# A change to a kernel

A Trainium2 kernel in raw Bass. Each change is traced through the code before it is run; then its result is given, and at the end why.

## The inputs

From the reference program:

~~~python
kernel_name = 'mk_xattn_ffn_d1_seqx_r4_7fadb3'
~~~

The reference program's inputs, by name, type and shape:

~~~text
x: float32 [4, 512, 512]
ctx_2048: float32 [4, 512, 512]
itok_BxS_0_1023: int32 [4, 512]
L0_xattn_W_kvc: float32 [512, 128]
L0_xattn_W_dq: float32 [512, 192]
L0_xattn_W_uq: float32 [192, 2048]
L0_xattn_W_qr: float32 [192, 1024]
L0_xattn_W_uk: float32 [128, 2048]
L0_xattn_W_kr: float32 [128, 64]
L0_xattn_W_uv: float32 [128, 2048]
L0_xattn_W_o: float32 [2048, 512]
L0_ffn_gate_w: float32 [2048, 512]
L0_ffn_gate_b: float32 [2048]
L0_ffn_val_w: float32 [2048, 512]
L0_ffn_val_b: float32 [2048]
L0_ffn_out_w: float32 [512, 2048]
L0_ffn_out_b: float32 [512]
~~~

## The kernel

This version passes the check below. Parts that the changes do not touch are left out, as marked.

~~~python
from contextlib import ExitStack
import numpy as np
import concourse.bass as bass
from concourse import mybir
ALU = mybir.AluOpType
ACT = mybir.ActivationFunctionType
AX = mybir.AxisListType
F32 = mybir.dt.float32
BF16 = mybir.dt.bfloat16
F16 = mybir.dt.float16
I32 = mybir.dt.int32
U32 = mybir.dt.uint32
P = 128
BATCH, LQ, LK, DM = 4, 512, 512, 512
H, HD, ROPE, KVC, QC = 16, 128, 64, 128, 192
# ... lines 16 to 21 stand in the diff
MAGIC = 12582912.0
QBIAS = 1536.0
QMAGIC = MAGIC + 26112.0
TOK = BATCH * LQ
T = TOK // P
KD = DM // P
NG = 4
GH = H // NG
FC = 4
FK = HID // P
# ... lines 32 to 36 left out
def wait(eng, sem, value):
    if not (isinstance(value, int) and value <= 0):
        eng.wait_ge(sem, value)
def build(nc, x, ctxT, itok, itokT, cs, cosn, sinn, wkvc, wdq, uqT, ukT, uvT, wo, qr, kr, gate, val, outw,
          gate_b, val_b, out_b, y):
    WMAX = LK // P
    ctx = ExitStack()
    with ctx:
        def sb(name, shape, dt=F32):
            return ctx.enter_context(nc.sbuf_tensor(name, shape, dt))
        def sem(name):
            return ctx.enter_context(nc.semaphore(name))
        bank = [ctx.enter_context(nc.psum_tensor(f"bank{n}", [P, 512], F32)) for n in range(8)]
        ps_s = bank[0:2]
        ps_pt, ps_ol = bank[2:4]
        ps_qa, ps_qb = bank[4:6]
        ps_out, ps_prep = bank[6:8]
# ... lines 54 to 59 left out
        kv_cT = sb("kv_cT", [P, TOK])
        kropeT = sb("kropeT", [P, TOK])
        identf = sb("identf", [P, P])
        identb = sb("identb", [P, P], BF16)
        identh = sb("identh", [P, P], F16)
        ones = sb("ones", [P, P])
        iota = sb("iota", [P, LK], F16)
        mhalf = sb("mhalf", [P, 1])
        rows_of = sb("rows_of", [P, 2])
# ... lines 69 to 85 left out
        off_i = sb("off_i", [P, T], I32)
        flag = sb("flag", [P, 1])
        flag_i = sb("flag_i", [P, 1], I32)
        seg_hi = {1: sb("seg_hi1", [P, T]), WMAX: seg_s}
        seg_lo = {1: sb("seg_lo1", [P, T]), WMAX: sb("seg_lo4", [P, T])}
# ... lines 91 to 126 left out
        qr1 = ph[:, 7168:9216].rearrange("p (s h n) -> p s h n", s=2, h=H // 2)
        qr2h = ph[:, 9216:10240].rearrange("p (h n) -> p h n", h=H // 2)
        qr2l = ph[:, 10240:10752].rearrange("p (h n) -> p h n", h=H // 4)
# ... lines 130 to 140 left out
        qcs = sb("qcs", [P, 3, 2, P], F16)
        csT = sb("csT", [P, 2, P])
        cs_sb = sb("cs_sb", [P, 2 * P])
        win = sb("win", [P, 4 * LK])
# ... lines 145 to 147 left out
        ssq = sums[:, 0:80].rearrange("p (s n c) -> p s n c", s=2, n=5)
# ... lines 149 to 151 left out
        up = sb("up", [P, 5])
        inv = sums[:, 105:110]
        undo = sb("undo", [P, 3])
        def key_windows(W):
            KB, HU = NARROW if W == 1 else P, GH // W
# ... lines 157 to 167 stand in the diff
        carry = sb("carry", [P, 1])
        carry_p = sb("carry_p", [P, 1])
        magic = sb("magic", [P, 3])
        ve = sb("ve", [P, 1])
        rstd = sb("rstd", [P, 1])
        ql = [sb(f"ql{n}", [P, GH, P]) for n in range(2)]
# ... lines 174 to 179 stand in the diff
        pr_all = sb("pr_all", [P, 2, 512])
        pr = [pr_all[:, n, :] for n in range(2)]
        cosn_sb, sinn_sb = pr
        mx4 = [sb(f"mx{n}", [P, GH]) for n in range(2)]
# ... lines 184 to 189 left out
        maskt4 = sb("maskt", [P, LK], BF16)
# ... lines 191 to 194 left out
        names = """const_ld seg_ld ctx_ld0 ctx_ld1 ctx_ld2 ctx_ld3 kvw_ld uw_ld vow_ld x0_ld x_ld qw_ld cs_ld st_ld bias_ld stored
            pool_const zeros sort_step onehot_ready perm_ps idx_ready seg_ready edge_ps
            flag_ready xnT_hi wdq_hi wdq_parts cs_idx y_idx kv_ps kv_ev kr_ps kr_mul kr_ready uqk_ps uqk_ev vo_ps vo_ev
            sc_done pv_done ql_done qr_done op_done xt_done qc_done kt_done
            max_done sub_done sum_done rec_done ol_ready rope_ab out_added win_copied mask_parts
            win_ready bn_done aggr_done veps_done xn_ready exp_done pt_ready ql_ready kv_ready
            xnT_ready qc_ready p_ready qr_ready rstd_ready sums_done w_round tern_done
# ... lines 202 to 208 stand in the diff
        S = {n: sem(n) for n in names}
        block = ctx.enter_context(nc.Block())
        @block.sync
        def _(sp):
# ... lines 213 to 217 left out
            sp.dma_start(kr_sb[:, 0:2, :], kr).then_inc(S["kvw_ld"], 16)
# ... lines 219 to 242 left out
            def phase1(W):
                NU = NG * W
# ... lines 245 to 280 left out
        def _(pe):
            def latent_keys(b):
                pe.wait_ge(S[f"ctx_ld{b}"], 16)
                wait(pe, S["kv_ev"], b - 1)
                for k in range(KD):
                    mm = nc.tensor.matmul(kv_bank[b % 2][:, :], wkvc_sb[:, k, :], ctx_sb[:, b, k, :],
# ... lines 287 to 290 left out
            for b in range(BATCH):
# ... lines 292 to 294 left out
                for r in range(4):
                    for q in range(4):
                        mm = nc.tensor.matmul(ps_ol[:, 2 * (4 * b + r):2 * (4 * b + r) + 2], onehot[:, b % 2, q, r * P:(r + 1) * P],
# ... lines 298 to 304 left out
            def query_product(g):
# ... lines 306 to 308 left out
                for j in range(GH):
# ... lines 310 to 312 left out
                    mm = nc.tensor.matmul(b[half:half + 64, j * P:(j + 1) * P], uqT_sb[:, h, P:QC], ukT_sb[:, h, :],
                                          start=True, stop=True)
                mm.then_inc(S["uqk_ps"], 1)
            def turn_x(i):
                wait(pe, S["kv_ready"], i)
                pe.wait_ge(S["xn_ready"], i + 1)
                for k in range(KD):
                    mm = nc.tensor.transpose(ps_prep[:, k * P:(k + 1) * P], xn[:, k * P:(k + 1) * P], identf[:, :])
# ... lines 321 to 343 left out
            for n in range(2):
                mm = nc.tensor.matmul(ps_ol[:, 32 + n * T:32 + (n + 1) * T], sel[:, n, :], seg_s[:, :], start=True, stop=True)
            mm.then_inc(S["edge_ps"], 1)
# ... lines 347 to 354 left out
            def output_products(heads):
                pe.wait_ge(S["vow_ld"], 32)
                pe.wait_ge(S["uqk_ev"], 2 * NG)
# ... lines 358 to 362 left out
            def phase1(W):
                NU, HU = NG * W, GH // W
                KB, KW, kwin, krz, kvwin, ol = key_windows(W)
                mask = mask4[:, 0:KW]
# ... lines 367 to 378 stand in the diff
                        o = ps_qa[:, j * P:(j + 1) * P]
                        for w, q in ((0, 0), (0, 1), (1, 0)):
                            nc.tensor.matmul(o, uqk1[:, w, h, :], qcs[:, 0, q, :], start=(w + q == 0), stop=False)
# ... lines 382 to 396 stand in the diff
                    wait(pe, scores_read, U - 1)
                    if s == 0:
                        pe.wait_ge(S["ql_ready"], G + 1)
# ... lines 400 to 415 stand in the diff
                    pe.wait_ge(S["kv_ready"], i + 1)
                    wait(pe, S["ol_ready"], U)
                    probs = ptT[0:KB, :].rearrange("p (s j w n) -> p s j w n", s=2, j=HU, w=W)
                    for w in range(W):
                        for k, q in ((0, 0), (0, 1), (1, 0)):
                            mm = nc.tensor.matmul(ps_ol[:, 0:HU * P], kvwin[:, k, w, :], probs[:, q, :, w, :],
                                                  start=(w + k + q == 0), stop=(w == W - 1 and k == 1))
                    mm.then_inc(S["pv_done"], 1)
                def out_proj(U, i, u, ended=None):
# ... lines 425 to 427 left out
                    for j in range(HU):
                        h = u * HU + j
                        for w, q in ((0, 0), (0, 1), (1, 0)):
                            mm = nc.tensor.matmul(ps_out[:, :], ol[u % 2][:, q, j, :], vo[:, h, w, :],
                                                  start=(h + w + q == 0), stop=(h == H - 1 and w == 1))
                    mm.then_inc(ended or S["op_done"], 1)
# ... lines 434 to 487 left out
            def gate_val(t, pair):
# ... lines 489 to 496 left out
                for half in range(2):
                    c = 2 * pair + half
                    for ps, w, done in ((ps_g, tern_g, "gate_ps"), (ps_v, tern_v, "val_ps")):
                        for k in range(KD):
                            mm = nc.tensor.matmul(ps[half][:, :], xqT[:, k, :], w[:, k, c * 512:(c + 1) * 512],
                                                  start=False, stop=(k == KD - 1))
                        mm.then_inc(S[done], 1)
            def down(t, n):
# ... lines 505 to 507 left out
                for k in range(8 * n, 8 * n + 8):
                    mm = nc.tensor.matmul(ps_o[:, :], hqT[:, k, :], tern_o[:, k, :], start=(k == 0), stop=(k == FK - 1))
# ... lines 510 to 536 left out
        def _(act):
            def xT_out(i):
                act.wait_ge(S["xt_done"], i + 1)
                wait(act, S["qc_done"], i)
                nc.scalar.copy(xnT_h[:, 0, :, :], ps_prep[:, :].rearrange("p (k n) -> p k n", k=KD)).then_inc(S["xnT_hi"], 1)
            def q_out(i):
                act.wait_ge(S["qc_done"], i + 1)
                wait(act, S["ql_done"], i * NG)
                wait(act, S["qr_done"], i * NG)
                wait(act, S["rope_ab"], i * NG)
                for rows, n in ((slice(0, P), 0), (slice(0, 64), 1), (slice(64, P), 2)):
                    nc.scalar.activation(qcs[rows, n, 0, :], ps_prep[rows, (n > 0) * P:((n > 0) + 1) * P],
# ... lines 549 to 561 stand in the diff
                act.wait_ge(S["kv_ps"], b + 1)
                nc.scalar.copy(kv_cT[:, b * LK:(b + 1) * LK], kv_bank[b % 2][:, :]).then_inc(S["kv_ev"], 1)
            keys_copy(0)
            keys_copy(1)
# ... lines 566 to 571 stand in the diff
            square(qr_in[:, :], 0, 2)
            square(wdq_in, 0, 3)
            keys_copy(3)
# ... lines 575 to 577 left out
            for g in range(NG):
# ... lines 579 to 588 left out
                if g == 0:
                    nc.scalar.activation(wdq_sb[:, 0, :, :].rearrange("p k n -> p (k n)"), wdq_in, ACT.Identity,
                                         scale=up[:, 3:4]).then_inc(S["wdq_hi"], 1)
                if g == 1:
                    act.wait_ge(S["vow_ld"], 32)
                    square(ternf[:, 10240:12288], 0, 0)
                    square(ternf[:, 0:8192], 1, 0, (0, 1024))
                if g == 2:
# ... lines 597 to 602 stand in the diff
                for to in (0, 64):
                    c = at // 16
                    ins = nc.scalar.activation(qr2h[to:to + 64, c:c + 4, :], qr_in[at:at + 64, 1024:1536].rearrange("p (h n) -> p h n", n=P),
                                               ACT.Identity, scale=up[at:at + 64, 2:3])
            ins.then_inc(S["qr_hi"], 1)
            def output_products_high(heads):
                act.wait_ge(S["scale_step"], 2 * SCALE_STEPS)
                act.wait_ge(S["kv_ps"], BATCH)
                for h in heads:
                    act.wait_ge(S["vo_ps"], h + 1)
                    nc.scalar.activation(vo[:, h, 0, :], vo_banks[h % 4][:, :],
                                         ACT.Identity, scale=up[:, 0:1]).then_inc(S["vo_hi"], 1)
            def phase1(W):
                NU, HU = NG * W, GH // W
                KB, KW, _, _, kvwin, ol = key_windows(W)
                nm, sm = ([r[:, 0:HU] for r in rs] for rs in (nm4, sm4))
# ... lines 619 to 632 stand in the diff
                    nc.scalar.copy(ol[r][:, 0, :, :], ps_ol[:, 0:HU * P].rearrange("p (j n) -> p j n", j=HU)).then_inc(S["ol_hi"], 1)
                def p_high(U, r):
                    act.wait_ge(S["p_ready"], U + 1)
                    wait(act, S["pt_ready"], 16 * U)
                    nc.scalar.copy(psplit[:, 0, :].rearrange("p (j k) -> p j k", j=HU)[:, :, 0:KW],
                                   pr[r][:, 0:HU * KW].rearrange("p (j k) -> p j k", j=HU)).then_inc(S["p_hi"], 1)
                def round_w(i, m):
                    if m == 0:
                        act.wait_ge(S["st_ld"], (i + 1) * 16 * NM)
                    nc.scalar.activation(stage[:, m, :], stage[:, m, :], ACT.Identity, scale=rgam[:, m:m + 1],
                                         bias=magic[:, 0:1]).then_inc(S["w_round"], 1)
                def sign_w(i, m):
                    c = i - WCH
                    act.wait_ge(S["w_round"], c * NM + m + 1)
                    nc.scalar.activation(tern[:, m, bass.ds(c * WC, WC)], stage[:, m, :], ACT.Sign,
                                         bias=magic[:, 1:2]).then_inc(S["tern_done"], 1)
                def tile(i, first=False, last=False, sums=False, terns=False):
                    for u in range(NU):
                        U, g = i * NU + u, u // W
                        if W == 1:
                            act.wait_ge(S["nm_done"], U + 1)
# ... lines 654 to 660 stand in the diff
                            nc.scalar.activation(pr[u % 2], pr[u % 2], ACT.Exp, scale=SCALE).then_inc(S["exp_done"], 1)
                        if u % W == 0:
                            if g < NG - 1:
# ... lines 664 to 674 left out
                        if u % W == 0 and g < NM and sums:
                            if g == 0:
                                act.wait_ge(S["st_ld"], (i + 1) * 16 * NM)
                            nc.scalar.activation(stage[:, g, :], stage[:, g, :], ACT.Abs,
                                                 accum_out=asum[:, g, bass.ds(i, 1)]).then_inc(S["sums_done"], 1)
# ... lines 680 to 747 left out
        def _(pool):
            nc.gpsimd.memset(identf[:, :], 0.0).then_inc(S["pool_const"], 1)
# ... lines 750 to 754 left out
            nc.gpsimd.iota(iota_i, pattern=[[1, LK]], base=0, channel_multiplier=0).then_inc(S["pool_const"], 1)
# ... lines 756 to 764 left out
            nc.gpsimd.memset(magic[:, 1:2], -MAGIC)
            nc.gpsimd.memset(magic[:, 2:3], QMAGIC)
            nc.gpsimd.memset(ssq[:, :, :, :], 0.0).then_inc(S["pool_const"], 1)
# ... lines 768 to 774 stand in the diff
            def gather_x(t):
                nc.gpsimd.indirect_dma_start(x_all[:, t, :], None, x, bass.IndirectOffsetOnAxis(ap=idx[:, t:t + 1].bitcast(U32), axis=0)) \
                    .then_inc(S["x_ld" if t else "x0_ld"], 16)
            def gather_cs(i):
                wait(pool, S["qc_done"], i)
                nc.gpsimd.tensor_copy(idx_cs[:, :], idx_b[:, bass.ds(i, 1)]).then_inc(S["cs_idx"], 1)
# ... lines 781 to 796 left out
            def phase1(W):
                NU, HU = NG * W, GH // W
                KW = key_windows(W)[1]
                rc = [r[:, 0:HU] for r in rc4]
# ... lines 801 to 808 stand in the diff
                        if W == 1 and g < NG - 1:
                            rope_add(i, g + 1)
                        elif W == 1 and not last:
# ... lines 812 to 814 left out
                        nc.gpsimd.tensor_tensor(p3, p3, rc[u % 2][:, :].unsqueeze(2).to_broadcast([P, HU, KW]),
                                                ALU.mult).then_inc(S["p_ready"], 1)
# ... lines 817 to 823 left out
                        if last and u == 1:
                            split_sx(0)
                        if last and u == 2:
                            inv_std(1, S["veps2"], S["rstd2"])
# ... lines 828 to 833 stand in the diff
                    tile(i)
                tile(T - 1, last=True)
            def x_bias(t):
                xt = x_all[:, bass.ds(t, 1), :].rearrange("p o n -> p (o n)")
                nc.gpsimd.tensor_tensor(xt, xt, ob_sb, ALU.add).then_inc(S["xb_ready"], 1)
            def scatter_y(t):
                pool.wait_ge(S["y_ready"], t + 1)
                wait(pool, S["stored"], t * 16)
                nc.gpsimd.tensor_copy(idx_y[:, :], idx[:, bass.ds(t, 1)]).then_inc(S["y_idx"], 1)
# ... lines 843 to 846 left out
            def split_sx(t):
                pool.wait_ge(S["sx2"], t + 1)
                wait(pool, S["xt2"], t)
                nc.gpsimd.tensor_tensor(sxs[:, :, 0:3], sx.unsqueeze(1).to_broadcast([P, 4, 3]),
                                        ones[:, 0:12].rearrange("p (g n) -> p g n", g=4), ALU.mult).then_inc(S["sx_high"], 1)
                pool.wait_ge(S["sx_high"], t + 1)
                nc.gpsimd.tensor_tensor(sxr, sx, sxs[:, 0, 0:1], ALU.subtract).then_inc(S["sx_mid"], 1)
                pool.wait_ge(S["sx_mid"], 2 * t + 1)
                nc.gpsimd.tensor_tensor(sxs[:, :, 3:5], sxr.unsqueeze(1).to_broadcast([P, 4, 2]),
                                        ones[:, 0:8].rearrange("p (g n) -> p g n", g=4), ALU.mult).then_inc(S["sx_mid"], 1)
# ... lines 857 to 886 left out
        def _(dve):
# ... lines 888 to 898 left out
            def stepped(ins):
                ins.then_inc(S["sort_step"], 1)
                step[0] += 1
                dve.wait_ge(S["sort_step"], step[0])
# ... lines 903 to 921 left out
            for b in range(BATCH):
# ... lines 923 to 928 left out
                nc.vector.tensor_tensor(pt_sb[:, :], ps_pt[:, :], sinn_sb, ALU.mult).then_inc(S["kr_mul"], 1)
                dve.wait_ge(S["kr_mul"], 2 * b + 2)
                nc.vector.tensor_tensor(kropeT[:, kb], kropeT[:, kb], pt_sb[:, :], ALU.add).then_inc(S["kr_ready"], 1)
# ... lines 932 to 936 left out
            nc.vector.tensor_tensor(idx_b[:, :], perm[:, :, 0], bpos[:, :], ALU.subtract).then_inc(S["idx_ready"], 1)
# ... lines 938 to 942 left out
            def scales(n, columns):
                a = columns
                nc.vector.tensor_reduce(ssum[:, :, a], ssq[:, :, a, :], AX.X, ALU.add).then_inc(S["sum_step"], 1)
                dve.wait_ge(S["tot_ps"], n + 1)
                stepped_s(nc.vector.tensor_copy(bound[:, :, a], ps_out[:, 0:2 * (a.stop - a.start)].rearrange("p (s n) -> p s n", s=2)))
                stepped_s(nc.vector.tensor_tensor(bound[:, 0, a], bound[:, 0, a], bound[:, 1, a], ALU.mult))
                stepped_s(nc.vector.tensor_scalar(bound[:, 0, a], bound[:, 0, a], 1e-30, None, ALU.max))
# ... lines 950 to 956 stand in the diff
            least, most = ps_ol[:, 2 * T:3 * T], ps_ol[:, 3 * T:4 * T]
            stepped(nc.vector.tensor_scalar(base[:, :], least, -float(LOOKBACK), 0.0, ALU.add, ALU.max))
            stepped(nc.vector.tensor_scalar(base[:, :], base[:, :], float(LK - NARROW), None, ALU.min))
            nc.vector.tensor_scalar(bad[:, 0, :], least, 0.0, None, ALU.is_lt)
# ... lines 961 to 971 left out
            def low(dst, src, n, high, rows=slice(0, P)):
                return nc.vector.scalar_tensor_tensor(out=dst, in0=src, scalar=up[rows, n:n + 1], in1=high,
                                                      op0=ALU.mult, op1=ALU.subtract)
            def stats(i, bn, aggr, veps):
                nc.vector.bn_stats(st6[:, :], x_all[:, bass.ds(i, 1), :].rearrange("p o n -> p (o n)")).then_inc(bn, 1)
# ... lines 977 to 980 left out
                nc.vector.tensor_scalar(ve[:, :], mv[:, 1:2], EPS, None, ALU.add).then_inc(veps, 1)
            def norm(i, rs, done):
                dve.wait_ge(rs, i + 1)
                nc.vector.tensor_scalar(xn[:, :], x_all[:, bass.ds(i, 1), :].rearrange("p o n -> p (o n)"),
                                        mv[:, 0:1], rstd[:, :], ALU.subtract, ALU.mult).then_inc(done, 1)
# ... lines 986 to 989 left out
            def x_low(i):
                dve.wait_ge(S["xnT_hi"], i + 1)
                nc.vector.tensor_tensor(xnT_h[:, 1, :, :], ps_prep[:, :].rearrange("p (k n) -> p k n", k=KD), xnT_h[:, 0, :, :],
                                        ALU.subtract).then_inc(S["xnT_ready"], 1)
            def q_low(i):
                dve.wait_ge(S["qc_hi"], i + 1)
# ... lines 996 to 1001 stand in the diff
                                               in1=ternf[:, n * 1024:(n + 1) * 1024], op0=ALU.mult, op1=ALU.mult,
                                               accum_out=ssq[:, 1, 0, n:n + 1]).then_inc(S["squared_too"], 1)
                dve.wait_ge(S["squared_too"], n - 3)
            for g in range(NG):
# ... lines 1006 to 1008 left out
                low(uqk1[:, 1, g * GH:(g + 1) * GH, :], a[:, :].rearrange("p (h n) -> p h n", h=GH), 1,
                    uqk1[:, 0, g * GH:(g + 1) * GH, :]).then_inc(S["uqk_ev"], 1)
                low(uqk2l[rows, hs, :], b[rows, :].rearrange("p (h n) -> p h n", h=GH), 1,
                    uqk2h[rows, g * GH:(g + 1) * GH, :], rows).then_inc(S["uqk_ev"], 1)
# ... lines 1013 to 1018 left out
                    square_half(6)
                if g == 1:
                    wdq_low()
# ... lines 1022 to 1029 stand in the diff
            low(qr1[:, 1, :, :], qr_in[:, 0:1024].rearrange("p (h n) -> p h n", n=P), 2, qr1[:, 0, :, :])
            for at in (0, 64):
                rows, c = slice(at, at + 64), at // 16
                ins = low(qr2l[rows, :, :], qr_in[rows, 1024:1536].rearrange("p (h n) -> p h n", n=P), 2, qr2h[rows, c:c + 4, :], rows)
            ins.then_inc(S["qr_parts"], 1)
            def output_products_low(heads):
                for h in heads:
                    dve.wait_ge(S["vo_hi"], h + 1)
                    low(vo[:, h, 1, :], vo_banks[h % 4][:, :], 0, vo[:, h, 0, :]).then_inc(S["vo_ev"], 1)
            def phase1(W):
                NU, HU = NG * W, GH // W
                KB, KW, kwin, krz, kvwin, ol = key_windows(W)
                mask, maskt = mask4[:, 0:KW], maskt4[:, 0:KW]
                mx, sm, rc, nm = ([r[:, 0:HU] for r in rs] for rs in (mx4, sm4, rc4, nm4))
                def first_key(i):
                    if W == 1:
                        return dve.value_load(off_i[0:1, bass.ds(i, 1)], min_val=0, max_val=TOK - NARROW)
                    return (i // 4) * LK
                def windows(i, off):
                    wait(dve, S["sc_done"], i * NU)
# ... lines 1050 to 1062 stand in the diff
                    dve.wait_ge(S["qr_done"], G + 1)
                    dve.wait_ge(S["qc_ready"], i + 1)
                    wait(dve, S["qr_ready"], G)
                    nc.vector.tensor_tensor(tA[:, :, :], ps_qb[:, 0:n * P].rearrange("p (j n) -> p j n", j=n),
                                            csT[:, 0, :].unsqueeze(1).to_broadcast([P, n, P]), ALU.mult)
                    for here, there in ((slice(0, 64), slice(64, P)), (slice(64, P), slice(0, 64))):
                        ins = nc.vector.tensor_tensor(tB[here, :, :], ps_qb[there, 0:n * P].rearrange("p (j n) -> p j n", j=n),
                                                      csT[there, 1, :].unsqueeze(1).to_broadcast([64, n, P]), ALU.mult)
                    ins.then_inc(S["rope_ab"], 1)
                def latent_out(U, r):
                    dve.wait_ge(S["ol_hi"], U + 1)
                    nc.vector.tensor_tensor(ol[r][:, 1, :, :], ps_ol[:, 0:HU * P].rearrange("p (j n) -> p j n", j=HU),
                                            ol[r][:, 0, :, :], ALU.subtract).then_inc(S["ol_ready"], 1)
                def keys_low(i):
                    dve.wait_ge(S["kv_hi"], i + 1)
                    low(kvwin[:, 1, :, :], ps_prep[0:KB, 0:W * P].rearrange("p (w n) -> p w n", w=W), 4,
                        kvwin[:, 0, :, :], slice(0, KB)).then_inc(S["kv_ready"], 1)
                def p_low(U, r):
                    dve.wait_ge(S["p_hi"], U + 1)
                    nc.vector.tensor_tensor(psplit[:, 1, :].rearrange("p (j k) -> p j k", j=HU)[:, :, 0:KW],
                                            pr[r][:, 0:HU * KW].rearrange("p (j k) -> p j k", j=HU),
                                            psplit[:, 0, :].rearrange("p (j k) -> p j k", j=HU)[:, :, 0:KW], ALU.subtract).then_inc(S["p_split"], 1)
                def tile(i, first=False, last=False):
                    for u in range(NU):
                        U, g = i * NU + u, u // W
# ... lines 1088 to 1105 stand in the diff
                            norm_x(0)
                            quant_x(0)
                        if u == NU - 1 and last:
                            norm_x(1)
                        if W == 1 and g < NG - 1:
# ... lines 1111 to 1116 stand in the diff
                            dve.wait_ge(S["sum_done"], U + 1)
                        nc.vector.reciprocal(rc[u % 2][:, :], sm[u % 2][:, :]).then_inc(S["rec_done"], 1)
                        if u % W == 0 and W > 1:
# ... lines 1120 to 1124 left out
                            dve.wait_ge(S["x_ld"], 16 * (T - 1))
                        if u == 0 and not last:
                            wait(dve, S["xt_done"], i + 1)
# ... lines 1128 to 1137 stand in the diff
                        if u == W and not last:
                            x_low(i + 1)
                        if u % W == 0 and g == 2 and not last:
                            q_low(i + 1)
                        if u % W == 0 and g == 2 and last:
                            scale_x(0)
# ... lines 1144 to 1150 stand in the diff
                    tile(i)
                dve.wait_ge(S["sums_done"], NM * WCH)
                nc.vector.tensor_reduce(asum1[:, :], asum[:, :, :], AX.X, ALU.add).then_inc(S["asum_red"], 1)
                dve.wait_ge(S["gam_ps"], 1)
                nc.vector.tensor_scalar(gam[:, :], ps_prep[:, 0:NM], 1.0 / (DM * HID), 1e-5, ALU.mult, ALU.max).then_inc(S["gam_a"], 1)
# ... lines 1156 to 1268 left out
def kernel(x, ctx_2048, itok_BxS_0_1023, L0_xattn_W_kvc, L0_xattn_W_dq, L0_xattn_W_uq, L0_xattn_W_qr,
# ... lines 1270 to 1275 left out
    inv = (np.float32(1.0) / np.float32(10000.0) ** (np.arange(half, dtype=np.float32) / np.float32(half))).astype(np.float32)
# ... lines 1277 to 1281 left out
    def halves(w):
# ... lines 1283 to 1316 left out
~~~

## The check

Each version is built for the chip and then run in the instruction-level simulator with its race detector on. The run must end, and the outputs must be finite and agree with the reference within bounds. A version can fail by a data race, a semaphore race, a deadlock, NaN or inf, wrong values, a read of memory that it has not written, or a refusal by the build. The simulator fills memory that was never written with NaN and refuses most reads of bytes that still belong to an earlier tile. The race detector takes semaphore waits and drains, with what follows from them, as order. Queue order serves between TensorE's matmuls and transposes, except in the row-tile case below; on another engine it does not order a compute instruction's write after an earlier compute instruction's read, whatever the distance. It also counts as data races, when nothing orders them, two engines on one PSUM bank and 32-partition quadrant, reads included; two matmuls from different row tiles of one tiling mode into one bank and quadrant; and two Pool instructions in which different Q7 cores both read or both write the same 16 partitions, the cores being counted from each operand's start partition. A wait on an engine's compute instruction covers its earlier compute instructions. Most reads of SBUF or PSUM bytes last written under another tensor's name are refused, padding included.

## Change 1, to the kernel above

~~~diff
--- before.py
+++ after.py
@@ -16,6 +16,7 @@
 HID = 2048
 LOOKBACK = 8
 NARROW = 96
+LOW = 4096.0
 NEG = -1e30
 EPS = 1e-5
 SCALE = float(1.0 / np.sqrt(HD + ROPE).astype(np.float32))
@@ -157,11 +158,19 @@
             KW, at = W * KB, W * P
             kwin = win[:, 0:KW]
             krz = win[:, at:at + 2 * KW].rearrange("p (n k) -> p n k", n=2)
-            kvwin = win[0:KB, 3 * at:4 * at].bitcast(F16).rearrange("p (s w n) -> p s w n", s=2, w=W)
+            kvwin = win[0:KB, 7 * LK // 4:2 * LK] if W == 1 else win[:, 3 * at:4 * at]
+            kvwin = kvwin.bitcast(F16).rearrange("p (s w n) -> p s w n", s=2, w=W)
             wide = win[:, 2 * LK:4 * LK].rearrange("p (r j n) -> p r j n", r=2, j=GH)
             ol = [(wide[:, n, :, :].rearrange("p j n -> p (j n)") if W == 1 else ol_few[:, n, :])
                   .bitcast(F16).rearrange("p (s j n) -> p s j n", s=2, j=GH // W) for n in range(2)]
             return KB, KW, kwin, krz, kvwin, ol
+        halves = win[:, 0:2 * LK].bitcast(F16)
+        keys, staged = halves[:, 0:9 * NARROW], halves[:, 9 * NARROW:18 * NARROW]
+        kk, st_kk = (k[:, 0:3 * NARROW].rearrange("p (s k) -> p s k", s=3) for k in (keys, staged))
+        kr3, st_kr = (k[:, 3 * NARROW:].rearrange("p (s n k) -> p s n k", s=3, n=2) for k in (keys, staged))
+        factors = sb("factors", [P, 18])
+        um, iu, w1, w2, qsc, lsc, nkn, sexp, nsexp, i34, u1i, nk12, pk12 = (factors[:, n:n + 1] for n in range(13))
+        rk, rk4 = factors[:, 14:16], factors[:, 16:18]
         mask4 = sb("mask", [P, LK], BF16)
         st6 = sb("st6", [P, 6])
         mv = sb("mv", [P, 2])
@@ -174,6 +183,8 @@
         wkvc_sb = ql[0]
         kr_sb = ql[1]
         qrt = [sb(f"qrt{n}", [P, GH // 2, P]) for n in range(2)]
+        q16 = [q[:, :, :].rearrange("p h n -> p (h n)").bitcast(F16).rearrange("p (s h n) -> p s h n", s=2, h=GH) for q in ql]
+        qr16 = [q[:, :, :].rearrange("p h n -> p (h n)").bitcast(F16).rearrange("p (s h n) -> p s h n", s=2, h=GH // 2) for q in qrt]
         tA = sb("tA", [P, GH // 2, P])
         sel = tA
         tB = sb("tB", [P, GH // 2, P])
@@ -202,7 +213,7 @@
             asum_red gam_ps gam_a
             bn2 aggr2 veps2 rstd2 xn2 gx2 sx2 xq_ready dx2 sgv_ready xt2 xqT_ready gate_ps val_ps
             b_ld brow_zero brow_ld bias_step sx_high sx_mid sx_parts
-            nm_done p_hi p_split kv_hi
+            nm_done p_hi p_split kv_hi lat_hi rope_sum rope_hi key_hi key_low key_third keys_in score_scale
             squared squared_too sum_step tot_ps scale_step qr_hi qr_parts uqk_hi vo_hi qc_hi ol_hi
             s_ready h_ready mh_part mh_done dh_done sh_done op_last
             h_round hq_ready hqT_ready0 hqT_ready1 down_half so_ready xb_ready y_ready""".split()
@@ -367,12 +378,25 @@
                 scores_read = S["exp_done" if W == 1 else "sub_done"]
                 def turn_keys(i):
                     pe.wait_ge(S["qc_ready"], i + 1)
-                    for w in range(W):
-                        mm = nc.tensor.transpose(ps_prep[0:KB, w * P:(w + 1) * P], kwin[:, w * KB:(w + 1) * KB], identf[:, :])
+                    if W == 1:
+                        for n in range(2):
+                            mm = nc.tensor.transpose(ps_prep[0:KB, 0:P].bitcast(F16)[:, n * P:(n + 1) * P], kk[:, n, :], identh[:, :])
+                    else:
+                        for w in range(W):
+                            mm = nc.tensor.transpose(ps_prep[:, w * P:(w + 1) * P], kwin[:, w * P:(w + 1) * P], identf[:, :])
                     mm.then_inc(S["kt_done"], 1)
                 def project(i, g):
                     G = i * NG + g
                     pe.wait_ge(S["qc_ready"], i + 1)
+                    wait(pe, S["rope_ab"], G)
+                    for j in range(GH // 2):
+                        c = g * GH // 2 + j
+                        o = ps_qb[:, j * P:(j + 1) * P]
+                        for w, q in ((0, 0), (0, 1), (1, 0)):
+                            nc.tensor.matmul(o, qr1[:, w, c, :], qcs[:, 0, q, :], start=(w + q == 0), stop=False)
+                        nc.tensor.matmul(o, qr2h[:, c, :], qcs[:, 1, 1, :], start=False, stop=False)
+                        mm = nc.tensor.matmul(o, qr2l[:, c % 4, :], qcs[:, 1 + c // 4, 0, :], start=False, stop=True)
+                    mm.then_inc(S["qr_done"], 1)
                     wait(pe, S["ql_ready"], G)
                     for j in range(GH):
                         h = g * GH + j
@@ -382,15 +406,6 @@
                         nc.tensor.matmul(o, uqk2h[:, h, :], qcs[:, 1, 1, :], start=False, stop=False)
                         mm = nc.tensor.matmul(o, uqk2l[:, h % 8, :], qcs[:, 1 + h // 8, 0, :], start=False, stop=True)
                     mm.then_inc(S["ql_done"], 1)
-                    wait(pe, S["rope_ab"], G)
-                    for j in range(GH // 2):
-                        c = g * GH // 2 + j
-                        o = ps_qb[:, j * P:(j + 1) * P]
-                        for w, q in ((0, 0), (0, 1), (1, 0)):
-                            nc.tensor.matmul(o, qr1[:, w, c, :], qcs[:, 0, q, :], start=(w + q == 0), stop=False)
-                        nc.tensor.matmul(o, qr2h[:, c, :], qcs[:, 1, 1, :], start=False, stop=False)
-                        mm = nc.tensor.matmul(o, qr2l[:, c % 4, :], qcs[:, 1 + c // 4, 0, :], start=False, stop=True)
-                    mm.then_inc(S["qr_done"], 1)
                 def scores(i, u):
                     U, g, s = i * NU + u, u // W, u % W
                     G = i * NG + g
@@ -400,16 +415,24 @@
                         pe.wait_ge(S["qr_ready"], G + 1)
                     if u == 0:
                         pe.wait_ge(S["win_ready"], i + 1)
+                        if W == 1:
+                            pe.wait_ge(S["keys_in"], i + 1)
                     bk = ps_s[u % 2]
                     nc.tensor.matmul(bk[:, 0:HU * KW], identb[:, :], mask[:, :].unsqueeze(1).to_broadcast([P, HU, KW]),
                                      start=True, stop=False)
-                    pair = min(2, HU)
                     for j in range(HU):
                         hh = s * HU + j
-                        nc.tensor.matmul(bk[:, j * KW:(j + 1) * KW], ql[g % 2][:, hh, :], kwin[:, :], start=False, stop=False)
-                        if j % pair == pair - 1:
-                            mm = nc.tensor.matmul(bk[:, (j + 1 - pair) * KW:(j + 1) * KW], qrt[g % 2][:, hh // 2, :],
-                                                  krz[:, hh % 2 + 1 - pair:hh % 2 + 1, :], start=False, stop=(j == HU - 1))
+                        o = bk[:, j * KW:(j + 1) * KW]
+                        if W > 1:
+                            nc.tensor.matmul(o, ql[g % 2][:, hh, :], kwin[:, :], start=False, stop=False)
+                            mm = nc.tensor.matmul(o, qrt[g % 2][:, hh // 2, :], krz[:, hh % 2, :], start=False, stop=(j == HU - 1))
+                            continue
+                        for q, k in ((0, 0), (0, 1), (1, 2)):
+                            nc.tensor.matmul(o, q16[g % 2][:, q, hh, :], kk[:, k, :], start=False, stop=False)
+                        if j % 2:
+                            for q, k in ((0, 0), (0, 1), (1, 2)):
+                                mm = nc.tensor.matmul(bk[:, (j - 1) * KW:(j + 1) * KW], qr16[g % 2][:, q, hh // 2, :],
+                                                      kr3[:, k, :, :], start=False, stop=(j == HU - 1 and q == 1))
                     mm.then_inc(S["sc_done"], 1)
                 def mix(U, i):
                     pe.wait_ge(S["pt_ready"], 16 * (U + 1))
@@ -549,13 +572,13 @@
                                          ACT.Identity)
                 nc.scalar.activation(qcs[0:64, 1, 1, :], ps_prep[0:64, P:2 * P], ACT.Identity)
                 nc.scalar.activation(csT[:, :, :], ps_prep[:, 2 * P:4 * P].rearrange("p (k n) -> p k n", k=2),
-                                     ACT.Identity, scale=undo[:, 2:3]).then_inc(S["qc_hi"], 1)
+                                     ACT.Identity, scale=w2).then_inc(S["qc_hi"], 1)
             count = [0]
-            def square(src, side, n, columns=None):
+            def square(src, side, n, columns=None, to=0):
                 for c in columns or range(0, src.shape[1], 1024):
                     w = min(1024, src.shape[1] - c)
                     nc.scalar.activation(psplit[:, :, :].rearrange("p s n -> p (s n)")[:, 0:w], src[:, c:c + w], ACT.Square,
-                                         accum_out=ssq[:, side, n, c // 1024:c // 1024 + 1]).then_inc(S["squared"], 1)
+                                         accum_out=ssq[:, side, n, to + c // 1024:to + c // 1024 + 1]).then_inc(S["squared"], 1)
                     count[0] += 1
                     act.wait_ge(S["squared"], count[0])
             def keys_copy(b):
@@ -566,6 +589,7 @@
             act.wait_ge(S["zeros"], 1)
             act.wait_ge(S["uw_ld"], 32)
             square(stf, 0, 1)
+            square(kr_sb[:, 0:2, :].rearrange("p k n -> p (k n)"), 1, 4, to=1)
             square(ternf[:, 8192:10240], 1, 1)
             keys_copy(2)
             act.wait_ge(S["qw_ld"], 32)
@@ -597,6 +621,7 @@
                     xT_out(0)
                     square(ternf[:, 0:8192], 1, 0, (2048,))
             square(ternf[:, 0:8192], 1, 0, (3072,))
+            act.wait_ge(S["score_scale"], 1)
             q_out(0)
             nc.scalar.activation(qr1[:, 0, :, :], qr_in[:, 0:1024].rearrange("p (h n) -> p h n", n=P), ACT.Identity, scale=up[:, 2:3])
             for at in (0, 64):
@@ -619,14 +644,20 @@
                 def keys_out(i):
                     act.wait_ge(S["kt_done"], i + 1)
                     wait(act, S["pv_done"], i * NU)
-                    nc.scalar.activation(kvwin[:, 0, :, :], ps_prep[0:KB, 0:W * P].rearrange("p (w n) -> p w n", w=W),
-                                         ACT.Identity, scale=up[0:KB, 4:5]).then_inc(S["kv_hi"], 1)
+                    if W == 1:
+                        nc.scalar.copy(kvwin[:, :, 0, :], ps_prep[0:KB, 0:P].bitcast(F16).rearrange("p (s n) -> p s n", s=2)).then_inc(S["kv_ready"], 1)
+                    else:
+                        nc.scalar.activation(kvwin[:, 0, :, :], ps_prep[:, 0:W * P].rearrange("p (w n) -> p w n", w=W),
+                                             ACT.Identity, scale=up[:, 4:5]).then_inc(S["kv_hi"], 1)
                 def ql_out(i, g):
                     G = i * NG + g
                     act.wait_ge(S["ql_done"], G + 1)
                     wait(act, S["sc_done"], (G - 1) * W)
-                    nc.scalar.activation(ql[g % 2][:, :, :], ps_qa[:, :].rearrange("p (h n) -> p h n", h=GH),
-                                         ACT.Identity, scale=undo[:, 1:2]).then_inc(S["ql_ready"], 1)
+                    latent = ps_qa[:, :].rearrange("p (h n) -> p h n", h=GH)
+                    if W > 1:
+                        nc.scalar.activation(ql[g % 2][:, :, :], latent, ACT.Identity, scale=undo[:, 1:2]).then_inc(S["ql_ready"], 1)
+                        return
+                    nc.scalar.activation(q16[g % 2][:, 0, :, :], latent, ACT.Identity, scale=qsc).then_inc(S["lat_hi"], 1)
                 def ol_high(U, r):
                     act.wait_ge(S["pv_done"], U + 1)
                     wait(act, S["op_done"], U - 1)
@@ -654,7 +685,7 @@
                             wait(act, S["p_split"], U - 1)
                             for j in range(HU):
                                 ins = nc.scalar.activation(pr[u % 2][:, j * KW:(j + 1) * KW], ps_s[u % 2][:, j * KW:(j + 1) * KW], ACT.Exp,
-                                                           scale=SCALE, bias=nm[u % 2][:, j:j + 1], accum_out=sm[u % 2][:, j:j + 1])
+                                                           scale=sexp, bias=nm[u % 2][:, j:j + 1], accum_out=sm[u % 2][:, j:j + 1])
                             ins.then_inc(S["exp_done"], 1)
                         else:
                             act.wait_ge(S["sub_done"], U + 1)
@@ -768,7 +799,7 @@
             pool.wait_ge(S["pool_const"], 7)
             nc.gpsimd.memset(ssq[:, 1, 2:5, 0:1], 1.0 / P).then_inc(S["pool_const"], 1)
             pool.wait_ge(S["pool_const"], 8)
-            nc.gpsimd.memset(ssq[:, 1, 3, 0:1], float(DM) / P)
+            nc.gpsimd.memset(ssq[:, 1, 3, 0:1], 16.0 * DM / P)
             nc.gpsimd.memset(qcs[:, :, :, :], 0.0).then_inc(S["zeros"], 1)
             nc.gpsimd.memset(sxs[:, :, :], 0.0)
             nc.gpsimd.memset(brow[:, :, :], 0.0).then_inc(S["brow_zero"], 1)
@@ -801,8 +832,26 @@
                 def rope_add(i, g):
                     G = i * NG + g
                     pool.wait_ge(S["rope_ab"], G + 1)
+                    if W == 1:
+                        nc.gpsimd.tensor_tensor(tA[:, :, :], tA[:, :, :], tB[:, :, :], ALU.add).then_inc(S["rope_sum"], 1)
+                        pool.wait_ge(S["rope_sum"], G + 1)
+                        wait(pool, S["sc_done"], G - 1)
+                        nc.gpsimd.tensor_tensor(qr16[g % 2][:, 0, :, :], tA[:, :, :], pk12.unsqueeze(2).to_broadcast([P, GH // 2, P]),
+                                                ALU.mult).then_inc(S["rope_hi"], 1)
+                        return
                     wait(pool, S["sc_done"], (G - 1) * W)
                     nc.gpsimd.tensor_tensor(qrt[g % 2][:, :, :], tA[:, :, :], tB[:, :, :], ALU.add).then_inc(S["qr_ready"], 1)
+                def stage_keys(i):
+                    off = pool.value_load(off_i[0:1, bass.ds(i, 1)], min_val=0, max_val=TOK - NARROW)
+                    wait(pool, S["keys_in"], i)
+                    nc.gpsimd.tensor_tensor(st_kk[:, 0, :], kv_cT[:, bass.ds(off, NARROW)], up[:, 4:5].to_broadcast([P, NARROW]),
+                                            ALU.mult).then_inc(S["key_hi"], 1)
+                    nc.gpsimd.tensor_tensor(st_kr[:, 0, :, :], kropeT[:, bass.ds(off, NARROW)].unsqueeze(1).to_broadcast([P, 2, NARROW]),
+                                            rk.unsqueeze(2).to_broadcast([P, 2, NARROW]), ALU.mult).then_inc(S["key_hi"], 1)
+                    pool.wait_ge(S["key_hi"], 2 * i + 2)
+                    nc.gpsimd.tensor_tensor(st_kk[:, 2, :], st_kk[:, 0, :], nkn.to_broadcast([P, NARROW]), ALU.mult).then_inc(S["key_third"], 1)
+                    nc.gpsimd.tensor_tensor(st_kr[:, 2, :, :], st_kr[:, 0, :, :], nk12.unsqueeze(1).to_broadcast([P, 2, NARROW]),
+                                            ALU.mult).then_inc(S["key_third"], 1)
                 def tile(i, last=False):
                     for u in range(NU):
                         U, g = i * NU + u, u // W
@@ -828,6 +877,12 @@
                         if u == 0 and not last:
                             inv_std(i + 1, S["veps_done"], S["rstd_ready"])
                             gather_cs(i + 1)
+                        if W == 1 and u == 1 and not last:
+                            stage_keys(i + 1)
+                if W == 1:
+                    pool.wait_ge(S["score_scale"], 1)
+                    pool.wait_ge(S["qr_parts"], 1)
+                    stage_keys(0)
                 rope_add(0, 0)
                 tile(0)
                 with pool.Fori(1, T - 1) as i:
@@ -950,7 +1005,7 @@
                 stepped_s(nc.vector.tensor_scalar(bexp[:, a], bound[:, 0, a].bitcast(I32), 24, None, ALU.logical_shift_right))
                 stepped_s(nc.vector.tensor_scalar(up[:, a].bitcast(I32), bexp[:, a], -float(1 << 23), 204.0 * (1 << 23), ALU.mult, ALU.add))
                 stepped_s(nc.vector.tensor_scalar(inv[:, a].bitcast(I32), bexp[:, a], float(1 << 23), 50.0 * (1 << 23), ALU.mult, ALU.add))
-            dve.wait_ge(S["squared"], 3 + 2 + 2 + 1 + 2)
+            dve.wait_ge(S["squared"], 3 + 1 + 2 + 2 + 1 + 2)
             scales(0, slice(1, 5))
             stepped_s(nc.vector.tensor_tensor(undo[:, 1:3], inv[:, 1:3], inv[:, 3:4].to_broadcast([P, 2]), ALU.mult))
             dve.wait_ge(S["edge_ps"], 1)
@@ -996,6 +1051,24 @@
                 nc.vector.tensor_tensor(qcs[:, 0, 1, :], ps_prep[:, 0:P], qcs[:, 0, 0, :], ALU.subtract)
                 nc.vector.tensor_tensor(qcs[64:P, 1, 1, :], ps_prep[64:P, P:2 * P], qcs[64:P, 2, 0, :],
                                         ALU.subtract).then_inc(S["qc_ready"], 1)
+            def score_factors():
+                tt, ts = nc.vector.tensor_tensor, nc.vector.tensor_scalar
+                tt(um, up[:, 1:2], up[:, 2:3], ALU.min)
+                tt(iu, inv[:, 1:2], inv[:, 2:3], ALU.max)
+                tt(i34, inv[:, 3:4], inv[:, 4:5], ALU.mult)
+                nc.vector.memset(nk12, -1.0 / LOW)
+                nc.vector.memset(pk12, 1.0 / LOW)
+                stepped(ts(rk, rows_of[:, :], up[:, 4:5], None, ALU.mult))
+                tt(w1, um, inv[:, 1:2], ALU.mult)
+                tt(w2, um, inv[:, 2:3], ALU.mult)
+                tt(u1i, up[:, 1:2], iu, ALU.mult)
+                tt(i34, i34, iu, ALU.mult)
+                stepped(ts(rk4, rows_of[:, :], iu, inv[:, 3:4], ALU.mult, ALU.mult))
+                ts(qsc, w1, 1.0 / LOW, None, ALU.mult)
+                ts(nkn, w1, -1.0 / LOW, None, ALU.mult)
+                ts(lsc, u1i, LOW, None, ALU.mult)
+                stepped(ts(sexp, i34, SCALE * LOW, 1e-25, ALU.mult, ALU.max))
+                ts(nsexp, sexp, -1.0, None, ALU.mult).then_inc(S["score_scale"], 1)
             def square_half(n):
                 dve.wait_ge(S["vow_ld"], 32)
                 nc.vector.scalar_tensor_tensor(out=ptT, in0=ternf[:, n * 1024:(n + 1) * 1024], scalar=1.0,
@@ -1022,8 +1095,9 @@
                 if g == 2:
                     x_low(0)
                     square_half(7)
+                    score_factors()
             q_low(0)
-            dve.wait_ge(S["squared"], 10 + 2 + 4)
+            dve.wait_ge(S["squared"], 11 + 2 + 4)
             scales(1, slice(0, 1))
             stepped_s(nc.vector.tensor_tensor(undo[:, 0:1], inv[:, 0:1], inv[:, 4:5], ALU.mult))
             dve.wait_ge(S["qr_hi"], 1)
@@ -1050,13 +1124,41 @@
                     wait(dve, S["kt_done"], i)
                     nc.vector.tensor_copy(kwin[:, :], kv_cT[:, bass.ds(off, KW)]).then_inc(S["win_copied"], 1)
                     for n in range(2):
-                        nc.vector.tensor_scalar(krz[:, n, :], kropeT[:, bass.ds(off, KW)], rows_of[:, n:n + 1], None,
+                        nc.vector.tensor_scalar(krz[:, n, :], kropeT[:, bass.ds(off, KW)], rk4[:, n:n + 1], None,
                                                 ALU.mult).then_inc(S["win_copied"], 1)
                     nc.vector.tensor_scalar(mask[:, :], iota[:, 0:KW], seg_hi[W][:, bass.ds(i, 1)], NEG, ALU.is_gt, ALU.mult).then_inc(S["mask_parts"], 1)
                     nc.vector.tensor_scalar(maskt[:, :], iota[:, 0:KW], seg_lo[W][:, bass.ds(i, 1)], NEG, ALU.is_lt, ALU.mult).then_inc(S["mask_parts"], 1)
                     dve.wait_ge(S["mask_parts"], 2 * i + 2)
                     dve.wait_ge(S["win_copied"], 3 * i + 3)
                     nc.vector.tensor_tensor(mask[:, :], mask[:, :], maskt[:, :], ALU.add).then_inc(S["win_ready"], 1)
+                def stage_low(i):
+                    off = first_key(i)
+                    nc.vector.tensor_scalar(mask4[:, KW:2 * KW], iota[:, 0:KW], seg_hi[W][:, bass.ds(i, 1)], NEG, ALU.is_gt, ALU.mult).then_inc(S["mask_parts"], 1)
+                    nc.vector.tensor_scalar(maskt[:, :], iota[:, 0:KW], seg_lo[W][:, bass.ds(i, 1)], NEG, ALU.is_lt, ALU.mult).then_inc(S["mask_parts"], 1)
+                    dve.wait_ge(S["key_hi"], 2 * i + 2)
+                    low(st_kk[:, 1, :], kv_cT[:, bass.ds(off, KW)], 4, st_kk[:, 0, :]).then_inc(S["key_low"], 1)
+                    for n in range(2):
+                        nc.vector.scalar_tensor_tensor(out=st_kr[:, 1, n, :], in0=kropeT[:, bass.ds(off, KW)], scalar=rk[:, n:n + 1],
+                                                       in1=st_kr[:, 0, n, :], op0=ALU.mult, op1=ALU.subtract).then_inc(S["key_low"], 1)
+                def take_keys(i):
+                    wait(dve, S["sc_done"], i * NU)
+                    wait(dve, S["kt_done"], i)
+                    dve.wait_ge(S["key_low"], 3 * i + 3)
+                    dve.wait_ge(S["key_third"], 2 * i + 2)
+                    nc.vector.tensor_copy(keys, staged).then_inc(S["keys_in"], 1)
+                    dve.wait_ge(S["mask_parts"], 2 * i + 2)
+                    nc.vector.tensor_tensor(mask[:, :], mask4[:, KW:2 * KW], maskt[:, :], ALU.add).then_inc(S["win_ready"], 1)
+                def latent_low(i, g):
+                    G = i * NG + g
+                    dve.wait_ge(S["lat_hi"], G + 1)
+                    nc.vector.scalar_tensor_tensor(out=q16[g % 2][:, 1, :, :], in0=q16[g % 2][:, 0, :, :], scalar=lsc,
+                                                   in1=ps_qa[:, :].rearrange("p (h n) -> p h n", h=GH),
+                                                   op0=ALU.mult, op1=ALU.subtract).then_inc(S["ql_ready"], 1)
+                def rope_low(i, g):
+                    G = i * NG + g
+                    dve.wait_ge(S["rope_hi"], G + 1)
+                    nc.vector.scalar_tensor_tensor(out=qr16[g % 2][:, 1, :, :], in0=qr16[g % 2][:, 0, :, :], scalar=LOW, in1=tA[:, :, :],
+                                                   op0=ALU.mult, op1=ALU.subtract).then_inc(S["qr_ready"], 1)
                 def rope_mul(i, g):
                     G = i * NG + g
                     n = GH // 2
@@ -1088,18 +1190,18 @@
                         sc3 = ps_s[u % 2][:, 0:HU * KW].rearrange("p (j n) -> p j n", j=HU)
                         p3 = pr[u % 2][:, 0:HU * KW].rearrange("p (j n) -> p j n", j=HU)
                         ends = u == NU - 1 and not last
-                        off = first_key(i + 1) if ends else None
+                        off = first_key(i + 1) if ends and W > 1 else None
                         dve.wait_ge(S["sc_done"], U + 1)
                         nc.vector.tensor_reduce(mx[u % 2][:, :], sc3, AX.X, ALU.max).then_inc(S["max_done"], 1)
                         dve.wait_ge(S["max_done"], U + 1)
                         if W == 1:
-                            nc.vector.tensor_scalar(nm[u % 2][:, :], mx[u % 2][:, :], -SCALE, None, ALU.mult).then_inc(S["nm_done"], 1)
+                            nc.vector.tensor_scalar(nm[u % 2][:, :], mx[u % 2][:, :], nsexp, None, ALU.mult).then_inc(S["nm_done"], 1)
                         else:
                             nc.vector.tensor_tensor(p3, sc3, mx[u % 2][:, :].unsqueeze(2).to_broadcast([P, HU, KW]),
                                                     ALU.subtract).then_inc(S["sub_done"], 1)
-                        if ends:
+                        if ends and W > 1:
                             windows(i + 1, off)
-                        if u == 1 and not last:
+                        if u == 1 and not last and W > 1:
                             norm(i + 1, S["rstd_ready"], S["xn_ready"])
                         if u == 1 and last:
                             dve.wait_ge(S["xt_done"], T)
@@ -1111,6 +1213,12 @@
                             rope_mul(i, g + 1)
                         elif W == 1 and not last:
                             rope_mul(i + 1, 0)
+                        if W == 1 and ends:
+                            take_keys(i + 1)
+                        if W == 1 and u == 1 and not last:
+                            norm(i + 1, S["rstd_ready"], S["xn_ready"])
+                        if W == 1 and u == 2 and not last:
+                            stage_low(i + 1)
                         dve.wait_ge(S["exp_done"], U + 1)
                         if W > 1:
                             nc.vector.tensor_reduce(sm[u % 2][:, :], p3, AX.X, ALU.add).then_inc(S["sum_done"], 1)
@@ -1128,10 +1236,16 @@
                             stats(i + 1, S["bn_done"], S["aggr_done"], S["veps_done"])
                         if last and u in (0, 2):
                             stats(u // 2, S["bn2"], S["aggr2"], S["veps2"])
+                        if W == 1 and g < NG - 1:
+                            latent_low(i, g + 1)
+                            rope_low(i, g + 1)
+                        elif W == 1 and not last:
+                            latent_low(i + 1, 0)
+                            rope_low(i + 1, 0)
                         p_low(U, u % 2)
                         if not (first and u == 0):
                             latent_out(U - 1, (u - 1) % 2)
-                        if u == 0:
+                        if u == 0 and W > 1:
                             keys_low(i)
                         if u == 1 and not first:
                             add_out(i - 1, S["op_done"], i * NU)
@@ -1144,7 +1258,13 @@
                 output_products_low(range(0, H // 2))
                 rope_mul(0, 0)
                 dve.wait_ge(S["zeros"], 1)
-                windows(0, first_key(0))
+                if W == 1:
+                    stage_low(0)
+                    take_keys(0)
+                    latent_low(0, 0)
+                    rope_low(0, 0)
+                else:
+                    windows(0, first_key(0))
                 output_products_low(range(H // 2, H))
                 tile(0, first=True)
                 with dve.Fori(1, WCH) as i:
~~~

### Trace

1. Hunks in order.
 - `LOW`; new `kvwin`, `keys` and `staged` views in `win`; new `factors`.
 - F16 views `q16`, `qr16` over `ql`, `qrt`; eight new semaphores.
 - PE: F16 `turn_keys`, `project` with the qr half first, `scores` with three-term F16 products.
 - ACT: `csT` scale, `square(..., to=)`, one square of `kr_sb`, `score_scale` wait, `keys_out`, `ql_out`, `exp` scale.
 - Pool: `ssq[1,3,0]`, `rope_add`, `stage_keys`.
 - DVE: squared counts 11 and 17, `score_factors`, `rk4`, `stage_low`, `take_keys`, `latent_low`, `rope_low`, `norm` moved, `keys_low` only for W > 1.

2. Do the `win` views overlap? `halves` is 2048 F16 elements. `keys` takes 0:864 and `staged` 864:1728. For W = 1 `kvwin` is F32 896:1024, that is F16 1792:2048, shaped 2x1x128. `wide` starts at F32 1024. Within each 864, `kk` has 288 and `kr3` 3x2x96 = 576. `q16` has 1024 halves and `qr16` 512, both exact. The 13 names use factors 0:13, with `rk` at 14:16 and `rk4` at 16:18. The views counted here are disjoint; `factors` itself is 72 bytes a partition.

3. Is each factor written before use? `um`, `iu`, `i34` and the memsets precede a `stepped` op, whose wait covers earlier DVE work. `w1`, `w2`, `u1i`, `i34`, `rk4` precede the next `stepped`. Then `qsc`, `nkn`, `lsc`, `sexp` are stepped, and `nsexp` raises `score_scale`. ACT waits for it before `q_out(0)`, Pool before `stage_keys(0)`. DVE issues `score_factors` before the `q_low(0)` that needs ACT, so no cycle forms. `rows_of` may come from Pool, but DVE has waited for squares that ACT started after `zeros`. If Pool writes it among the constants, that chain orders it; the writer is left out.

4. Does the algebra agree? Latent raw is L·up1·up3. The high part is multiplied by um·inv1/4096. `lsc` = up1·iu·4096 restores raw, so low is minus the residual. Key three is the high key times -um·inv1/4096, giving residual·um·up3/4096·K·up4, positive and of the same scale. Rope: `csT` carries um·inv2, so the sum is R·um·up3. `pk12` gives /4096, `rope_low` the negative residual, `nk12` its factor. `sexp` = iu·inv3·inv4·4096·SCALE undoes both. The W = 4 path uses the true `ql` and `kwin`, and `rk4` = rows·iu·inv3 cancels um·up3. Consistent.

5. Can F16 overflow? `up` is about 2^14 over the bound. The factor 16 in `ssq[1,3,0]` takes two bits from up3, so raw is at most about 2^26. The high part is 2^14 and the residual about 2^15. Rope adds sqrt(2): 2^15.5 is about 46000, below 65504. The key rope bound gains the norm of `kr` through column 1. The 1e-25 floor keeps a -1e30 mask at -1e5 or lower. Closed.

6. Square counts: `kr_sb[:, 0:2, :]` is 256 wide, one trip, column `to` = 1 of 8. 10 becomes 11 and 16 becomes 17. Is the load landed for ACT? The direct `kvw_ld` wait is left out. ACT has waited for `kv_ps`, from PE work that needs this load group; the deciding PE line is not printed.

7. Key staging, tile 0: Pool waits `score_scale` and `qr_parts`, so DVE is past its readings of `qr_in` and ACT's are covered through `qr_hi`. It writes high parts, `key_hi` = 2, waits, then thirds, `key_third` = 2. DVE `stage_low(0)` waits for 2 and gives `key_low` = 3. `take_keys(0)` waits 3 and 2, copies, and `keys_in` = 1.
 Tile 5: at u = 1 Pool calls `stage_keys(6)` and waits `keys_in` >= 6, which `take_keys(5)` gave. At u = 2 DVE waits `key_hi` >= 14. At u = 3 it waits `sc_done` 24, `kt_done` 6, `key_low` 21, `key_third` 14.
 Tile 14 stages 15, the last column; tile 15 stages nothing.

8. Could Pool overwrite `staged` under a reader? `keys_in` comes from the copy, after the DVE low operations, and the copy waits for the thirds. Could DVE overwrite `maskt` or `mask4[:, 96:192]` under its own earlier add? That add raises `win_ready`; PE waits, then raises `sc_done`, for which DVE has waited. `keys` are guarded by both `sc_done` and `kt_done`.

9. Query halves, G = 6: Pool waits `rope_ab` 7, adds in `tA`, waits `rope_sum` 7, then `sc_done` 5, so scores 4 has finished with slot 0. DVE waits `rope_hi` 7 before the low half. The next `rope_mul` follows DVE's own `qr_ready` wait, so `tA` is free. `ql_out` waits `sc_done` 5, `latent_low` waits `lat_hi` 7. PE waits `ql_ready` before reusing `ps_qa`, now raised after both readers. All Pool operands start at partition 0, so each core keeps its partitions.

10. `scores`: four heads fill 384 columns. Three latent matmuls per head and three 192-column rope matmuls per odd j, accumulating over the mask. The last has q = 1 at j = 3 and carries `sc_done`. `qr16` pairs with `kr3[:, k, :, :]`, even head first. PE waits both `keys_in` and `win_ready`.

11. `turn_keys`: F16 transposes with `identh` into F16 columns 0:128 and 128:256 of 96 partitions, all aligned even runs. The Trainium skill's PSUM page says such pairs land at their own addresses. ACT copies them and raises `kv_ready`; `turn_x` and `mix` wait for that. It waits only `qc_ready`; its call after `scores(i, 0)` is left out, but the old `kwin` needed the same placement.

12. New cycles? DVE now waits `lat_hi` 1 before `output_products_low(8..15)`. ACT's place for `ql_out(0, 0)` is left out; `rope_mul(0, 0)` already stood there and needs the same PE `project`. At u = 1 `norm` now follows `rope_mul(i, 2)`, which needs `project(i, 2)` before `turn_x(i+1)`; PE's tile order is left out. Within a trip, `reciprocal` precedes `latent_low`, so Pool's `p_ready` and ACT's `p_high` can proceed whichever order ACT uses. No printed line closes a ring.

13. Operands: `latent_low` has one PSUM input. Pool touches only SBUF. DVE's two SBUF inputs start at partition 0. Two pointer scalars in `rk4` are both F32. Legal.

14. Forecast: a pass. The riskiest new access is Pool's rewrite of `staged`, closed by `wait(pool, S["keys_in"], i)`. The remaining doubt is a deadlock through the unprinted ACT and PE orders.

Verdict before the run: it passes the check (chance of passing: 77 in 100).

### Result

The version passed the check.

## Why change 1 passed

A near version failed with a data race:

~~~text
RaceCondition: Single-core race (core 0)
WRITE(win) without proper synchronization with prior op READ(win) which is Activation instruction #41, but this WRITE is only synchronized with Activation instructions through #30.
Prior Instruction I-5753 : ACT Activation out=[dt.float16@projw_set+7168:[[10752, 128], [1, 1024]]] in=[dt.float32@win_set+512:[[2048, 128], [1, 1024]], 0, dt.float32@up_set+2:[[5, 128], [1, 1]], 0] func=ActivationFunctionType.Identity 
[cut]
~~~

From that version to this one:

~~~diff
--- before.py
+++ after.py
@@ -882,4 +882,5 @@
                 if W == 1:
                     pool.wait_ge(S["score_scale"], 1)
+                    pool.wait_ge(S["qr_parts"], 1)
                     stage_keys(0)
                 rope_add(0, 0)
~~~

The riskiest place is Pool's first staging into `staged`. `staged` is halves 864:1728 of `win`, that is F32 elements 432:864. The message places the prior ACT read at `win_set+512` with 1024 elements and scale `up_set+2`. That fits the activation that reads `qr_in[:, 0:1024]` with `scale=up[:, 2:3]`, so elements 512:864 are shared.

`score_scale` cannot cover this read. ACT itself waits for `score_scale` before `q_out(0)`, and reads `qr_in` after that. The near version had only this wait ahead of `stage_keys(0)`. The message cuts off the writer. `st_kk[:, 0, :]` is F32 elements 432:480 and misses the read; the next Pool write, `st_kr[:, 0, :, :]`, is 576:672 and lies inside it, so that is the likely writer.

The line that differs is `pool.wait_ge(S["qr_parts"], 1)`. ACT ends its `qr_in` reads with `ins.then_inc(S["qr_hi"], 1)`. DVE waits `qr_hi` 1, makes its own low reads and raises `qr_parts`. One wait therefore covers the readers on both engines. Before the change the window writes stood on DVE, after its `qr_hi` wait.

The deciding rule comes from the message and the stated check: a write needs an order, from semaphore waits or drains and what follows from them, after another engine's read of the same bytes. Later trips are held by `wait(pool, S["keys_in"], i)`.

On a chip. No chip run of this version is shown, and a pass in the simulator leaves that open.

The trace in hindsight. The forecast was right. Step 7 decided it: it ties `qr_parts` to DVE's reads and, through `qr_hi`, to ACT's. Step 14 ranked the `keys_in` wait as the riskiest, while the near version's run failed on the first staging. The counts for tile 5 recompute: `key_hi` 14, `sc_done` 24, `kt_done` 6, `key_low` 21, `key_third` 14. Steps 3, 6, 11 and 12 rested on left-out lines: the writer of `rows_of`, the `kvw_ld` chain, the place of `turn_keys`, and the ACT and PE orders. The pass settles these for the check, including the deadlock doubt.

To carry over. When a new writer on another engine reuses a buffer that held setup data, check that its wait follows every reader's last read, and not a semaphore that a reader waits for before it reads.
